# A change to a kernel

A Trainium2 kernel in Tile for eight cores. Each change is traced through the code before it is run; then its result is given, and at the end why.

## The inputs

From the reference program:

~~~python
kernel_name = 'mk_adaln_d1_jaxref_r8_4c51af'
~~~

The reference program's inputs, by name, type and shape, before any split over the cores:

~~~text
L0_attn_x: bfloat16 [1, 2048, 256]
L0_attn_in_proj_w: bfloat16 [1160, 256]
L0_attn_conv_w: bfloat16 [640, 4]
L0_attn_conv_b: bfloat16 [640]
L0_attn_dt_bias: bfloat16 [8]
L0_attn_A_log: bfloat16 [8]
L0_attn_D: bfloat16 [8]
L0_attn_norm_w: bfloat16 [512]
L0_attn_out_proj_w: bfloat16 [256, 512]
L0_ffn_router_w: bfloat16 [256, 64]
L0_ffn_router_bias: bfloat16 [64]
L0_ffn_wg: bfloat16 [64, 256, 64]
L0_ffn_wu: bfloat16 [64, 256, 64]
L0_ffn_wd: bfloat16 [64, 64, 256]
L0_ffn_swg: bfloat16 [2, 256, 256]
L0_ffn_swu: bfloat16 [2, 256, 256]
L0_ffn_swd: bfloat16 [2, 256, 256]
L0_c: bfloat16 [1, 256]
L0_wmod: bfloat16 [256, 1536]
~~~

## The kernel

This version passes the check below.

~~~python
import contextlib
import numpy as np
import ml_dtypes
import concourse.bass as bass
from concourse import mybir
from concourse.libnrt import PhysicalAddress
from concourse.replica_groups import get_dma_mask_from_physical, logical_to_physical_core_id
BF = mybir.dt.bfloat16
F32 = mybir.dt.float32
ACT = mybir.ActivationFunctionType
ALU = mybir.AluOpType
NC8 = 8
ALL = [list(range(NC8))]
def input_shard_spec():
    return {}
def _tables():
    i = np.arange(128)
    ident = np.eye(128, dtype=np.float32)
    U = (i[:, None] > i[None, :]).astype(np.float32)
    V = (i[:, None] <= i[None, :]).astype(np.float32)
    one = np.ones((128, 128), np.float32)
    dup = ident[:, 64:128]
    nhi = i % 16
    dm = (np.arange(16)[None, :] == nhi[:, None]).astype(np.float32)
    cb = np.concatenate([ident, dup, U, V, one, V, dm], axis=1).astype(ml_dtypes.bfloat16)
    core = np.zeros((NC8, 128, 130), np.float32)
    jj = i // 16
    for r in range(NC8):
        core[r, :, 0] = float(r > 0)
        core[r, :, 1] = (jj < r)
        for k in range(NC8):
            core[r, k, 2:130] = ((jj < k) & (k < r))
    return cb, core
def kernel(tc, ins, outs):
    nc = tc.nc
    cb_np, core_np = _tables()
    cb_d = nc.inline_tensor(cb_np, name="k_cb")
    core_d = nc.inline_tensor(core_np, name="k_core")
    out = outs[0]
    x_d = ins["L0_attn_x"]
    pools = []
    def mkpool(**kw):
        p = tc.tile_pool(**kw)
        pools.append(p)
        return p.__enter__()
    cst = mkpool(name="cst", bufs=1)
    wk = mkpool(name="wk", bufs=1)
    act_pool = mkpool(name="actp", bufs=12)
    sg_pool = mkpool(name="sgp", bufs=3)
    ps = mkpool(name="ps", bufs=6, space=bass.MemoryType.PSUM)
    pa = mkpool(name="pa", bufs=1, space=bass.MemoryType.PSUM)
    dr = mkpool(name="dr", bufs=1, space=bass.MemoryType.DRAM)
    def psum(shape, dt=F32):
        return ps.tile(shape, dt, tag="b", name="psb")
    V = nc.vector
    S = nc.scalar
    G = nc.gpsimd
    T = nc.tensor
    def mm(o, l, r, start, stop):
        return T.matmul(o, l, r, start=start, stop=stop)
    SY = nc.sync
    BID = mybir.EngineType
    stack = contextlib.ExitStack()
    stack.enter_context(tc.manual_schedule(engines={BID.PE, BID.DVE, BID.Activation, BID.SP, BID.Pool}))
    S.preload_act_table_set("natural_log_exp_and_others")
    cT = cst.tile([128, 2], BF, name="cT")
    S.dma_start(cT[:], ins["L0_c"][0, :].rearrange("(k p) -> p k", p=128))
    cw = cst.tile([128, 5, 4], BF, name="cw")
    S.dma_start(cw[:], ins["L0_attn_conv_w"][:, :].rearrange("(t p) k -> p t k", p=128))
    cbA = cst.tile([128, 192], BF, name="cbA")
    S.dma_start(cbA[:], cb_d[:, 0:192])
    ident = cbA[:, 0:128]
    identx = cbA[:, 0:192]
    wmod = cst.tile([128, 2, 1536], BF, name="wmod")
    wm_v = ins["L0_wmod"][:, :].rearrange("(k p) m -> p k m", p=128)
    win = cst.tile([128, 9, 256], BF, name="win")
    ipw = ins["L0_attn_in_proj_w"]
    pid = SY.partition_id()
    xt = wk.tile([128, 2, 256], BF, name="xt")
    SY.dma_start(xt[:], x_d[0, bass.ds(pid * 256, 256), :].rearrange("(t p) d -> p t d", p=128))
    xh = wk.tile([4, 256], BF, name="xh")
    SY.dma_start(xh[:], x_d[0, bass.ds((pid * 256 + 2044) % 2048, 4), :])
    SY.dma_start(win[:, 4:9, :], ipw[512:1152, :].rearrange("(t p) d -> p t d", p=128))
    wdtr = cst.tile([8, 256], BF, name="wdtr")
    SY.dma_start(wdtr[:], ipw[1152:1160, :])
    cbB = cst.tile([128, 528], BF, name="cbB")
    SY.dma_start(cbB[:], cb_d[:, 192:720])
    Ub = cbB[:, 0:128]
    Vb = cbB[:, 128:256]
    V1b = cbB[:, 128:384]
    maskG = cbB[:, 128:512]
    dm = cbB[:, 512:528]
    onesb = cbB[:, 256:384]
    SY.dma_start(win[:, 0:4, :], ipw[0:512, :].rearrange("(t p) d -> p t d", p=128))
    core = cst.tile([128, 130], F32, name="core")
    SY.dma_start(core[:], core_d[bass.ds(pid, 1), :, :].rearrange("a p c -> p (a c)"))
    flag = core[:, 0:1]
    valid = core[:, 1:2]
    sel = core[0:8, 2:130]
    SY.dma_start(wmod[:, :, 512:1536], wm_v[:, :, 512:1536])
    wor = cst.tile([128, 2, 512], BF, name="wor")
    SY.dma_start(wor[:], ins["L0_attn_out_proj_w"][:, :].rearrange("(t p) e -> p t e", p=128))
    rw = cst.tile([128, 2, 64], BF, name="rw")
    SY.dma_start(rw[:], ins["L0_ffn_router_w"][:, :].rearrange("(p k) e -> p k e", k=2))
    swg = cst.tile([128, 2, 2, 256], BF, name="swg")
    SY.dma_start(swg[:], ins["L0_ffn_swg"][:, :, :].rearrange("s (p k) h -> p s k h", k=2))
    swu = cst.tile([128, 2, 2, 256], BF, name="swu")
    SY.dma_start(swu[:], ins["L0_ffn_swu"][:, :, :].rearrange("s (p k) h -> p s k h", k=2))
    hv = cst.tile([128, 3, 8], BF, name="hv")
    G.dma_start(hv[:, 1, :], ins["L0_attn_A_log"][:].partition_broadcast(128))
    cbr = cst.tile([1, 640], BF, name="cbr")
    G.dma_start(cbr[:], ins["L0_attn_conv_b"][:].unsqueeze(0))
    G.dma_start(hv[:, 0, :], ins["L0_attn_dt_bias"][:].partition_broadcast(128))
    G.dma_start(wmod[:, :, 0:512], wm_v[:, :, 0:512])
    NCH = 8
    EC = 64 // NCH
    wgs, wus, wds = [], [], []
    for c in range(NCH):
        wgs.append(cst.tile([128, EC, 2, 64], BF, name=f"wg{c}"))
        wus.append(cst.tile([128, EC, 2, 64], BF, name=f"wu{c}"))
        wds.append(cst.tile([128, EC // 2, 256], BF, name=f"wd{c}"))
    def load_gu0(c):
        es = slice(c * EC, (c + 1) * EC)
        return [SY.dma_start(wgs[c][:], ins["L0_ffn_wg"][es, :, :].rearrange("e (p k) f -> p e k f", k=2))]
    def load_gu1(c):
        es = slice(c * EC, (c + 1) * EC)
        return [SY.dma_start(wus[c][:], ins["L0_ffn_wu"][es, :, :].rearrange("e (p k) f -> p e k f", k=2))]
    def load_gu(c):
        return load_gu0(c) + load_gu1(c)
    def load_d(c):
        es = slice(c * EC, (c + 1) * EC)
        return [SY.dma_start(wds[c][:], ins["L0_ffn_wd"][es, :, :].rearrange("(i a) f d -> (a f) i d", a=2))]
    acc = [pa.tile([128, 512], F32, name=f"acc{t}") for t in range(2)]
    warm = cst.tile([128, 512], BF, name="warm")
    V.memset(warm[:], 0.0)
    epsb = cst.tile([128, 2], F32, name="epsb")
    V.memset(epsb[:, 0:1], 1e-5)
    V.memset(epsb[:, 1:2], 1e-6)
    lw = wk.tile([128, 8, 112], BF, name="lw")
    V.memset(lw[:], 0.0)
    def dummy(n, cols=512):
        for _ in range(n):
            mm(acc[1][:, 0:cols], warm[:, 0:128], warm[:, 0:cols], True, True)
    def gated(d, name):
        tc.add_manual_dep(d.ins, name, mybir.DependencyInfo(mybir.DependencyClass.Sync, mybir.DependencyReason.DATA), reason="order")
    recvA = wk.tile([8, 8], F32, name="recvA")
    colA = tc.collective(replica_groups=ALL, shared_outs=[recvA[:]], sems=1)
    ccA = colA.__enter__()
    dummy(9)
    csl = cst.tile([128, 4, 2], F32, name="csl")
    S.activation(csl[:, 0, :], cT[:], ACT.Exp, scale=-1.0)
    V.tensor_scalar_add(csl[:, 1, :], csl[:, 0, :], 1.0)
    V.reciprocal(csl[:, 2, :], csl[:, 1, :])
    cs = cst.tile([128, 2], BF, name="cs")
    V.tensor_mul(cs[:], csl[:, 2, :], cT[:])
    csb = cst.tile([128, 2, 128], BF, name="csb")
    md = cst.tile([128, 12], F32, name="md")
    mdp = cst.tile([128, 4], F32, name="mdp")
    def modmm(m, mps):
        sec = m // 2
        for k in range(2):
            if sec in (3, 4):
                l = wmod[:, k, sec * 256 + (m % 2):(sec + 1) * 256:2]
            else:
                l = wmod[:, k, m * 128:(m + 1) * 128]
            mm(mps[:, m:m + 1], l, cs[:, k:k + 1], k == 0, k == 1)
    dg = cst.tile([128, 4, 4, 128], BF, name="dg")
    dgx = cst.tile([128, 4, 192], BF, name="dgx")
    cwf = cst.tile([128, 5, 4], F32, name="cwf")
    def mkdg(eng, ft, k):
        o, i = (dg[:, ft, k, :], ident) if ft < 4 else (dgx[:, k, :], identx)
        if eng is S:
            S.mul(o, i, cwf[:, ft, k:k + 1])
        else:
            eng.tensor_scalar_mul(o, i, cwf[:, ft, k:k + 1])
    V.tensor_copy(cwf[:], cw[:])
    for k in range(4):
        mkdg(V, 0, k)
    for k in range(4):
        mkdg(S, 1, k)
    for ft in (2, 3):
        for k in range(4):
            mkdg(G, ft, k)
    G.dma_start(hv[:, 2, :], ins["L0_attn_D"][:].partition_broadcast(128))
    nwT = cst.tile([128, 4], BF, name="nwT")
    G.dma_start(nwT[:], ins["L0_attn_norm_w"][:].rearrange("(t p) -> p t", p=128))
    rb = cst.tile([128, 64], BF, name="rb")
    G.dma_start(rb[:], ins["L0_ffn_router_bias"][:].partition_broadcast(128))
    G.tensor_copy(csb[:], cs[:].unsqueeze(2).to_broadcast([128, 2, 128]))
    An = cst.tile([128, 8], F32, name="An")
    S.activation(An[:], hv[:, 1, :], ACT.Exp)
    z = wk.tile([128, 2, 256], BF, name="z")
    zh = wk.tile([4, 256], BF, name="zh")
    st1 = wk.tile([128, 3, 6], F32, name="st1")
    ag1 = wk.tile([128, 3, 4], F32, name="ag1")
    winT = cst.tile([128, 2, 1160], BF, name="winT")
    wtp = [psum([128, 640], BF) for _ in range(2)]
    dummy(1)
    for kd in (1, 0):
        p = wtp[kd]
        for j, t in enumerate(range(4, 9)):
            T.transpose(p[:, j * 128:(j + 1) * 128], win[:, t, kd * 128:(kd + 1) * 128], ident)
    dummy(1)
    wdp = psum([128, 2, 8], BF)
    for kd in range(2):
        T.transpose(wdp[:, kd, :], wdtr[:, kd * 128:(kd + 1) * 128], ident[0:8, 0:8])
    V.bn_stats(st1[:, 0, :], xt[:, 0, :])
    V.bn_stats(st1[:, 1, :], xt[:, 1, :])
    V.bn_aggr(ag1[:, 0, 0:2], st1[:, 0, :])
    V.bn_aggr(ag1[:, 1, 0:2], st1[:, 1, :])
    V.bn_stats(st1[0:4, 2, :], xh[:])
    V.bn_aggr(ag1[0:4, 2, 0:2], st1[0:4, 2, :])
    S.activation(ag1[:, 0:2, 2], ag1[:, 0:2, 1], ACT.Ln, bias=epsb[:, 0:1])
    S.activation(ag1[:, 0:2, 3], ag1[:, 0:2, 2], ACT.Exp, scale=-0.5)
    S.activation(ag1[0:4, 2, 2:3], ag1[0:4, 2, 1:2], ACT.Ln, bias=epsb[0:4, 0:1])
    S.activation(ag1[0:4, 2, 3:4], ag1[0:4, 2, 2:3], ACT.Exp, scale=-0.5)
    V.tensor_copy(winT[:, 1, 512:1152], wtp[1][:])
    for t in range(2):
        V.tensor_scalar(z[:, t, :], xt[:, t, :], ag1[:, t, 0:1], ag1[:, t, 3:4], ALU.subtract, ALU.mult)
    V.tensor_scalar(zh[:], xh[:], ag1[0:4, 2, 0:1], ag1[0:4, 2, 3:4], ALU.subtract, ALU.mult)
    S.copy(winT[:, 0, 512:1152], wtp[0][:])
    onesr = cbB[0:1, 256:384]
    hT = wk.tile([128, 2, 260], BF, name="hT")
    mps = psum([128, 12])
    for m in range(4):
        modmm(m, mps)
    dummy(1)
    hp_ = [psum([128, 260], BF) for _ in range(2)]
    for t in range(2):
        for kd in range(2):
            T.transpose(hp_[kd][:, 4 + t * 128:4 + (t + 1) * 128], z[:, t, kd * 128:(kd + 1) * 128], ident)
    for kd in range(2):
        T.transpose(hp_[kd][:, 0:4], zh[:, kd * 128:(kd + 1) * 128], ident[0:4, 0:4])
    for t in range(2):
        if t:
            dummy(1)
        mm(acc[t][:], onesr, cbr[:, 0:512], True, False)
    V.tensor_scalar_add(mdp[:, 0:2], mps[:, 2:4], 1.0)
    V.tensor_copy(md[:, 0:4], mps[:, 0:4])
    V.tensor_copy(winT[:, :, 1152:1160], wdp[:])
    V.tensor_scalar(hT[:, 0, 0:260], hp_[0][:, 0:260], mdp[:, 0:1], md[:, 0:1], ALU.mult, ALU.add)
    S.activation(hT[:, 1, 0:260], hp_[1][:, 0:260], ACT.Identity, bias=md[:, 1:2], scale=mdp[:, 1:2])
    dps = psum([128, 2, 8])
    for t in range(2):
        for kd in range(2):
            mm(dps[:, t, :], hT[:, kd, 4 + t * 128:4 + (t + 1) * 128], winT[:, kd, 1152:1160], kd == 0, False)
        mm(dps[:, t, :], onesr, hv[0:1, 0, :], False, True)
    ub = wk.tile([128, 5, 260], BF, name="ub")
    up = {}
    def umm(ft):
        p = psum([128, 260])
        for kd in range(2):
            mm(p[:, 0:259], winT[:, kd, 512 + ft * 128:512 + (ft + 1) * 128], hT[:, kd, 1:260], kd == 0, kd == 1)
        up[ft] = p
    def uev(ft, eng):
        (S.copy if eng is S else V.tensor_copy)(ub[:, ft, 0:259], up[ft][:, 0:259])
    for ft in range(5):
        umm(ft)
    gate_p = []
    def gateT(kd):
        p = psum([128, 512], BF)
        for t in range(4):
            T.transpose(p[:, t * 128:(t + 1) * 128], win[:, t, kd * 128:(kd + 1) * 128], ident)
        gate_p.append(p)
    gateT(0)
    dtw = wk.tile([128, 6, 2, 8], F32, name="dtw")
    aH = wk.tile([128, 2, 8], BF, name="aH")
    S.activation(dtw[:, 1], dps[:], ACT.Abs)
    S.activation(dtw[:, 2], dtw[:, 1], ACT.Exp, scale=-1.0)
    S.activation(dtw[:, 3], dtw[:, 2], ACT.Ln, bias=1.0)
    for k in range(4):
        mkdg(V, 4, k)
    V.scalar_tensor_tensor(dtw[:, 4], dps[:], 0.0, dtw[:, 3], ALU.max, ALU.add)
    V.scalar_tensor_tensor(aH[:, 1::-1, :], dtw[:, 4], -1.0, An[:].unsqueeze(1).to_broadcast([128, 2, 8]), ALU.mult, ALU.mult)
    dt = dtw[:, 4]
    abf = aH[:, 1::-1, :]
    uev(0, S)
    uev(1, S)
    uev(2, S)
    uev(3, V)
    uev(4, V)
    def convx(t, fts):
        for ft in fts:
            for k in range(4):
                mm(acc[t][:, ft * 128:(ft + 1) * 128], ub[:, ft, t * 128 + k:t * 128 + k + 128], dg[:, ft, k, :], False, k == 3 and ft == 3)
    xs = wk.tile([128, 2, 512], BF, name="xs")
    xd = wk.tile([128, 2, 512], BF, name="xd")
    Bs = wk.tile([128, 2, 64], BF, name="Bs")
    eps_ = psum([128, 26])
    aHf = aH[:].rearrange("p a h -> p (a h)")
    mm(eps_[:, 0:16], Ub, aHf[:, 0:16], True, False)
    mm(eps_[:, 8:16], onesb, aHf[:, 0:8], False, False)
    mm(eps_[:, 16:24], onesb, aHf[:, 0:8], False, False)
    mm(eps_[:, 16:24], onesb, aHf[:, 8:16], False, False)
    for hh in range(2):
        mm(eps_[hh * 64:(hh + 1) * 64, 24:25], cbr[0:1, 576:640], onesr[:, 0:1], False, True)
    wE = wk.tile([128, 2, 2, 8], F32, name="wE")
    atot = wk.tile([1, 8], F32, name="atot")
    S.activation(wE[:, 0], eps_[:, 0:16].rearrange("p (a h) -> p a h", a=2), ACT.Exp)
    S.copy(atot[:], eps_[0:1, 16:24])
    gateT(1)
    S.preload_act_table_set("silu_and_others")
    (sA,) = ccA.sems
    iA = ccA.remote_dma_broadcast_einops(recvA[:], atot[:], remote_sem=sA, repeat="R p c -> S (R p) c")
    ccA.wait_inc(sA, iA, acquire=[recvA[:]])
    colA.__exit__(None, None, None)
    V.tensor_scalar_mul(ub[:, :, 0:3], ub[:, :, 0:3], flag)
    wgi = V.tensor_mul(wE[:, 1, ::-1, :], wE[:, 0], dt[:, ::-1, :])
    wgt = wE[:, 1]
    aU = wk.tile([128, 2, 8, 128], BF, name="aU")
    def mkaU(E, t):
        E.tensor_mul(aU[:, t], Ub.unsqueeze(1).to_broadcast([128, 8, 128]), abf[:, t, :].unsqueeze(2).to_broadcast([128, 8, 128]))
    mkaU(G, 0)
    V.tensor_copy(winT[:, 0, 0:512], gate_p[0][:])
    V.tensor_copy(winT[:, 1, 0:512], gate_p[1][:])
    convx(1, (0, 1, 2, 3))
    pB = psum([128, 2, 64])
    for t in range(2):
        for k in range(4):
            mm(pB[:, t, :], ub[:, 4, t * 128 + k:t * 128 + k + 128], dgx[:, k, 0:64], k == 0, False)
        mm(pB[:, t, :], onesr, cbr[:, 512:576], False, True)
    convx(0, (0, 1, 2, 3))
    def silux(t, hf):
        c = slice(hf * 256, hf * 256 + 256)
        S.activation(xs[:, t, c], acc[t][:, c], ACT.Silu)
    def mkxd(t, hf):
        c = slice(hf * 256, hf * 256 + 256)
        V.tensor_mul(xd[:, t, c].rearrange("p (h q) -> p h q", h=4), xs[:, t, c].rearrange("p (h q) -> p h q", h=4),
                     wgt[:, t, hf * 4:hf * 4 + 4].unsqueeze(2).to_broadcast([128, 4, 64]))
    cbC = cst.tile([128, 1], F32, name="cbC")
    V.tensor_copy(cbC[:], eps_[:, 24:25])
    dmv = cst.tile([128, 16], BF, name="dmv")
    V.tensor_scalar_mul(dmv[:], dm, valid)
    mkaU(V, 1)
    silux(1, 0)
    silux(1, 1)
    mkxd(1, 0)
    mkxd(1, 1)
    pC = psum([128, 256])
    for k in range(4):
        mm(pC[:], dgx[:, k, 64:192], ub[:, 4, k:k + 256], k == 0, k == 3)
    sg = wk.tile([128, 4, 256], BF, name="sg")
    sg_p = []
    for i2 in range(2):
        p = psum([128, 2, 256])
        for i in range(2):
            ft = i2 * 2 + i
            for kd in range(2):
                mm(p[:, i, :], winT[:, kd, ft * 128:(ft + 1) * 128], hT[:, kd, 4:260], kd == 0, kd == 1)
        sg_p.append(p)
    S.activation(Bs[:], pB[:], ACT.Silu)
    silux(0, 0)
    silux(0, 1)
    mkxd(0, 0)
    mkxd(0, 1)
    CT = wk.tile([128, 256], BF, name="CT")
    BT = wk.tile([64, 256], BF, name="BT")
    S.activation(CT[:], pC[:], ACT.Silu, bias=cbC[:, 0:1])
    for i2 in range(2):
        S.activation(sg[:, i2 * 2:i2 * 2 + 2, :], sg_p[i2][:], ACT.Silu)
    S.preload_act_table_set("natural_log_exp_and_others")
    mps2 = psum([128, 12])
    for m in range(4, 10):
        modmm(m, mps2)
    xdt = wk.tile([128, 2, 512], BF, name="xdt")
    xD = wk.tile([128, 2, 512], BF, name="xD")
    def mkx(o, t, w):
        G.tensor_mul(o[:, t, :].rearrange("p (h q) -> p h q", h=8), xs[:, t, :].rearrange("p (h q) -> p h q", h=8),
                     w.unsqueeze(2).to_broadcast([128, 8, 64]))
    mkx(xdt, 1, dt[:, 1, :])
    mkx(xD, 1, hv[:, 2, :])
    recvS = wk.tile([128, 4, 512], BF, name="recvS")
    colS = tc.collective(replica_groups=ALL, shared_outs=[recvS[:]], sems=1)
    ccS = colS.__enter__()
    mkx(xdt, 0, dt[:, 0, :])
    sp = psum([64, 512])
    for t in (1, 0):
        for hf in range(2):
            c = slice(hf * 256, hf * 256 + 256)
            mm(sp[:, c], Bs[:, t, :], xd[:, t, c], t == 1 and hf == 0, t == 0 and hf == 1)
    pBT = psum([64, 256], BF)
    for t in range(2):
        T.transpose(pBT[:, t * 128:(t + 1) * 128], Bs[:, t, :], ident)
    st_sb = wk.tile([64, 512], BF, name="st_sb")
    ev = V.tensor_copy(st_sb[:], sp[:])
    (sS,) = ccS.sems
    iS = ccS.remote_dma_broadcast_einops(recvS[:], st_sb[:], remote_sem=sS, repeat="R (b a) c -> S (R a) b c", sizes={"a": 16})
    ccS.wait_inc(sS, iS, acquire=[recvS[:]])
    colS.__exit__(None, None, None)
    swd = cst.tile([128, 4, 256], BF, name="swd")
    stream = []
    def push(ds, after=None):
        for d in ds:
            if len(stream) >= 3:
                gated(d, stream[-3].ins.name)
            if after is not None:
                gated(d, after.ins.name)
                after = None
            stream.append(d)
    push(load_gu(0), wgi)
    push(load_gu(1), ev)
    push([SY.dma_start(swd[:], ins["L0_ffn_swd"][:, :, :].rearrange("s (q p) d -> p (s q) d", p=128))])
    for c in range(2, NCH):
        push(load_gu(c))
        push(load_d(c - 2))
    for c in range(NCH - 2, NCH):
        push(load_d(c))
    V.tensor_copy(BT[:], pBT[:])
    mkx(xD, 0, hv[:, 2, :])
    wps = psum([128, 8])
    mm(wps[:], sel, recvA[:], True, True)
    wx = wk.tile([128, 8], F32, name="wx")
    S.activation(wx[:], wps[:], ACT.Exp)
    L0 = wk.tile([128, 8, 256], BF, name="L0")
    L1 = wk.tile([128, 8, 128], BF, name="L1")
    M0 = wk.tile([128, 8, 256], BF, name="M0")
    M1 = wk.tile([128, 8, 128], BF, name="M1")
    sdo = wk.tile([128, 4, 256], BF, name="sdo")
    Cp = wk.tile([128, 4, 256], BF, name="Cp")
    for i2 in range(2):
        p = psum([128, 2, 256])
        for j in range(2):
            i = i2 * 2 + j
            for hh in range(2):
                q = slice(hh * 64, (hh + 1) * 64)
                h = 2 * i + hh
                mm(p[q, j, :], abf[:, 0, h:h + 1].to_broadcast([128, 64]), V1b, True, False)
                mm(p[q, j, 128:256], abf[:, 1, h:h + 1].to_broadcast([128, 64]), Vb, False, True)
        S.activation(sdo[:, i2 * 2:i2 * 2 + 2, :], p[:], ACT.Exp)
    nwf = cst.tile([128, 4], F32, name="nwf")
    G.tensor_copy(nwf[:], nwT[:])
    gp = psum([128, 384])
    mm(gp[:, 0:256], BT[:, 0:128], CT[0:64, :], True, True)
    mm(gp[:, 256:384], BT[:, 128:256], CT[0:64, 128:256], True, True)
    Gm = wk.tile([128, 384], BF, name="Gm")
    V.tensor_mul(Gm[:], gp[:], maskG)
    V.tensor_copy(md[:, 4:10], mps2[:, 4:10])
    V.tensor_scalar_add(mdp[:, 2:4], md[:, 8:10], 1.0)
    ga = cst.tile([128, 3, 2], F32, name="ga")
    def clampg(o, t0, t1, src):
        V.tensor_scalar(t0, src, 0.0, 0.5, ALU.is_ge, ALU.subtract)
        V.scalar_tensor_tensor(t1, src, -1.0, src, ALU.mult, ALU.max)
        V.tensor_scalar(t1, t1, 0.25, 2.0, ALU.max, ALU.mult)
        V.tensor_mul(o, t0, t1)
    clampg(ga[:, 2, :], ga[:, 0, :], ga[:, 1, :], md[:, 4:6])
    dga = cst.tile([128, 2, 128], BF, name="dga")
    for kh in range(2):
        V.tensor_scalar_mul(dga[:, kh, :], ident, ga[:, 2, kh:kh + 1])
    V.tensor_mul(lw[:, :, 48:64], dmv[:].unsqueeze(1).to_broadcast([128, 8, 16]), wx[:].unsqueeze(2).to_broadcast([128, 8, 16]))
    for t in range(2):
        ts_ = slice(t * 128, (t + 1) * 128)
        G.tensor_mul(Cp[:, :, ts_], sdo[:, :, ts_], CT[:, ts_].unsqueeze(1).to_broadcast([128, 4, 128]))
    for hp in range(4):
        p = psum([128, 2, 256])
        for j in range(2):
            h = hp * 2 + j
            mm(p[:, j, :], aU[:, 0, h, :], V1b, True, False)
            mm(p[:, j, 128:256], abf[:, 1, h:h + 1].to_broadcast([128, 128]), Vb, False, True)
        S.activation(L0[:, hp * 2:hp * 2 + 2, :], p[:], ACT.Exp)
        if hp % 2:
            c = slice(hp * 2 - 2, hp * 2 + 2)
            V.tensor_mul(M0[:, c], L0[:, c], Gm[:, 0:256].unsqueeze(1).to_broadcast([128, 4, 256]))
    yps = [psum([128, 4, 128]) for _ in range(2)]
    sin_p = psum([128, 4, 64])
    sin = wk.tile([128, 4, 64], BF, name="sin")
    yf = wk.tile([128, 2, 4, 128], BF, name="yf")
    ysq = wk.tile([128, 2, 4, 128], BF, name="ysq")
    l1p = []
    for hq in range(2):
        p = psum([128, 4, 128])
        for j in range(4):
            mm(p[:, j, :], aU[:, 1, hq * 4 + j, :], Vb, True, True)
        S.activation(L1[:, hq * 4:hq * 4 + 4, :], p[:], ACT.Exp)
    woT = cst.tile([128, 4, 256], BF, name="woT")
    for i in range(4):
        for b in range(4):
            for hh in range(2):
                h = 2 * i + hh
                mm(sin_p[hh * 64:hh * 64 + 64, i, :], lw[:, h, 48 - b * 16:112 - b * 16], recvS[:, b, h * 64:(h + 1) * 64], b == 0, b == 3)
    V.tensor_copy(sin[:], sin_p[:])
    for t in range(2):
        for i in range(4):
            mm(yps[t][:, i, :], xD[:, t, i * 128:(i + 1) * 128], ident, i == 0, False)
    def ydiag(t, s_, m_):
        for i in range(4):
            for hh in range(2):
                h = i * 2 + hh
                mm(yps[t][hh * 64:(hh + 1) * 64, i, :], xdt[:, s_, h * 64:(h + 1) * 64], m_(h), False, False)
    def yoff(t):
        for i in range(4):
            for hh in range(2):
                q = slice(hh * 64, (hh + 1) * 64)
                mm(yps[t][q, i, :], sin[q, i, :], Cp[q, i, t * 128:(t + 1) * 128], False, i == 3)
    ydiag(0, 0, lambda h: M0[:, h, 0:128])
    yoff(0)
    wop = []
    for e2 in range(2):
        p = psum([128, 2, 256])
        for j in range(2):
            for kh in range(2):
                mm(p[:, j, kh * 128:(kh + 1) * 128], wor[:, kh, (e2 * 2 + j) * 128:(e2 * 2 + j + 1) * 128], dga[:, kh, :], j == 0 and kh == 0, j == 1 and kh == 1)
        wop.append(p)
    for e2 in range(2):
        for j in range(2):
            S.mul(woT[:, e2 * 2 + j, :], wop[e2][:, j, :], nwf[:, e2 * 2 + j:e2 * 2 + j + 1])
    for hq in range(2):
        c = slice(hq * 4, hq * 4 + 4)
        V.tensor_mul(M1[:, c], L1[:, c], Gm[:, 256:384].unsqueeze(1).to_broadcast([128, 4, 128]))
    V.tensor_mul(yf[:, 0], yps[0][:], sg[:, :, 0:128])
    V.tensor_mul(ysq[:, 0], yf[:, 0], yf[:, 0])
    ydiag(1, 0, lambda h: M0[:, h, 128:256])
    yoff_first = False
    ydiag(1, 1, lambda h: M1[:, h, :])
    yoff(1)
    V.tensor_mul(yf[:, 1], yps[1][:], sg[:, :, 128:256])
    V.tensor_mul(ysq[:, 1], yf[:, 1], yf[:, 1])
    z2 = wk.tile([128, 2, 256], BF, name="z2")
    rr = wk.tile([128, 2, 2], F32, name="rr")
    onec = onesb[:, 0:1]
    h2T = wk.tile([128, 2, 256], BF, name="h2T")
    st2 = wk.tile([128, 2, 6], F32, name="st2")
    ag2 = wk.tile([128, 2, 4], F32, name="ag2")
    x1 = wk.tile([128, 2, 256], F32, name="x1")
    op = [psum([128, 256]) for _ in range(2)]
    vps = [psum([128, 2]) for _ in range(2)]
    def vsum(t):
        for i in range(4):
            mm(vps[t][:, 0:1], ysq[:, t, i, :], onec, i == 0, i == 3)
    def oproj(t):
        for i in range(4):
            mm(op[t][:], yf[:, t, i, :], woT[:, i, :], i == 0, i == 3)
    def rstd(t):
        S.activation(rr[:, 0, t:t + 1], vps[t][:, 0:1], ACT.Ln, bias=epsb[:, 1:2], scale=1.0 / 512)
        S.activation(rr[:, 1, t:t + 1], rr[:, 0, t:t + 1], ACT.Exp, scale=-0.5)
    for t in range(2):
        vsum(t)
        oproj(t)
        rstd(t)
    def res(t):
        V.scalar_tensor_tensor(x1[:, t, :], op[t][:], rr[:, 1, t:t + 1], xt[:, t, :], ALU.mult, ALU.add)
    def rstd2(t):
        V.bn_aggr(ag2[:, t, 0:2], st2[:, t, :])
        S.activation(ag2[:, t, 2:3], ag2[:, t, 1:2], ACT.Ln, bias=epsb[:, 0:1])
        S.activation(ag2[:, t, 3:4], ag2[:, t, 2:3], ACT.Exp, scale=-0.5)
    res(0)
    V.bn_stats(st2[:, 0, :], x1[:, 0, :])
    res(1)
    rstd2(0)
    V.bn_stats(st2[:, 1, :], x1[:, 1, :])
    rstd2(1)
    for t in range(2):
        V.tensor_scalar(z2[:, t, :], x1[:, t, :], ag2[:, t, 0:1], ag2[:, t, 3:4], ALU.subtract, ALU.mult)
    dummy(8)
    h2p = [psum([128, 256], BF) for _ in range(2)]
    lps = [psum([128, 64]) for _ in range(2)]
    lb = [wk.tile([128, 4, 64], F32, name=f"lb{t}") for t in range(2)]
    sm = [wk.tile([128, 16], F32, name=f"sm{t}") for t in range(2)]
    cm = [wk.tile([128, 64], BF, name=f"cm{t}") for t in range(2)]
    for t in range(2):
        ts_ = slice(t * 128, (t + 1) * 128)
        for k in range(2):
            T.transpose(h2p[t][:, k * 128:(k + 1) * 128], z2[:, t, k::2], ident)
        dummy(1)
        V.tensor_scalar(h2T[:, 0, ts_], h2p[t][:, 0:128], mdp[:, 2:3], md[:, 6:7], ALU.mult, ALU.add)
        h2ev = S.activation(h2T[:, 1, ts_], h2p[t][:, 128:256], ACT.Identity, bias=md[:, 7:8], scale=mdp[:, 3:4])
    for t in range(2):
        ts_ = slice(t * 128, (t + 1) * 128)
        for k in range(2):
            mm(lps[t][:], h2T[:, k, ts_], rw[:, k, :], k == 0, k == 1)
        V.reduce_max(sm[t][:, 9:10], lps[t][:], axis=mybir.AxisListType.X, negate=True)
        S.activation(lb[t][:, 1, :], lps[t][:], ACT.Exp, bias=sm[t][:, 9:10])
    combT = wk.tile([64, 256], BF, name="combT")
    comb_d = dr.tile([64, 256], BF, name="comb_d")
    cbts = [wk.tile([128, 8, 256], BF, name=f"cbt{c}") for c in range(4)]
    NG = 18
    LAG = 8
    acts = {}
    pgu = {}
    def gu_mm(g):
        pg = psum([128, 2, 256])
        pu = psum([128, 2, 256])
        for (pp, sw, ws) in ((pg, swg, wgs), (pu, swu, wus)):
            for m in range(2):
                for k in range(2):
                    if g < 2:
                        for a in range(2):
                            mm(pp[a * 64:(a + 1) * 64, m, :], sw[:, g, k, m * 128 + a * 64:m * 128 + (a + 1) * 64], h2T[:, k, :], k == 0, k == 1)
                    else:
                        i = (g - 2) * 2 + m
                        c, r = divmod(i, EC // 2)
                        for a in range(2):
                            mm(pp[a * 64:(a + 1) * 64, m, :], ws[c][:, 2 * r + a, k, :], h2T[:, k, :], k == 0, k == 1)
        pgu[g] = (pg, pu)
    def gu_ew(g):
        pg, pu = pgu.pop(g)
        sgt = sg_pool.tile([128, 2, 256], BF, name="sgt")
        S.activation(sgt[:], pg[:], ACT.Silu)
        at = act_pool.tile([128, 2, 256], BF, name="at")
        V.tensor_mul(at[:], sgt[:], pu[:])
        acts[g] = at
    def scale(g):
        if g >= 2:
            at = acts[g]
            a2 = act_pool.tile([128, 2, 256], BF, name="a2", tag="a2", bufs=9)
            c, r = divmod((g - 2) * 2, 8)
            V.tensor_mul(a2[:], at[:], cbts[c][:, r:r + 2, :])
            acts[g] = a2
    def down(g, ts):
        at = acts[g]
        for t in ts:
            for m in range(2):
                if g < 2:
                    r = swd[:, g * 2 + m, :]
                else:
                    i = (g - 2) * 2 + m
                    c, q = divmod(i, EC // 2)
                    r = wds[c][:, q, :]
                for a in range(2):
                    mm(acc[t][a * 64:(a + 1) * 64, 0:256], at[:, m, t * 128 + a * 64:t * 128 + (a + 1) * 64], r, g == 0 and m == 0, g == NG - 1 and m == 1)
    gu_mm(0)
    gu_mm(1)
    for t in range(2):
        V.tensor_add(lb[t][:, 0, :], lps[t][:], rb[:])
        V.max(sm[t][:, 0:8], lb[t][:, 0, :])
    S.preload_act_table_set("silu_and_others")
    def combine(t):
        V.scalar_tensor_tensor(lb[t][:, 2, :], lb[t][:, 0, :], sm[t][:, 3:4], lb[t][:, 1, :], ALU.is_ge, ALU.mult, accum_out=sm[t][:, 10:11])
        V.reciprocal(sm[t][:, 11:12], sm[t][:, 10:11])
        V.tensor_scalar_mul(cm[t][:], lb[t][:, 2, :], sm[t][:, 11:12])
    combine(0)
    combine(1)
    gu_ew(0)
    gu_ew(1)
    gu_mm(2)
    cps = psum([64, 256], BF)
    for t in range(2):
        T.transpose(cps[:, t * 128:(t + 1) * 128], cm[t][:], ident)
    V.tensor_copy(combT[:], cps[:])
    G.dma_start(comb_d[:], combT[:])
    cv = comb_d[:, :].rearrange("(i a) t -> a i t", a=2)
    for c in range(4):
        for a in range(2):
            G.dma_start(cbts[c][a * 64:(a + 1) * 64, :, :], cv[a, c * 8:(c + 1) * 8, :].unsqueeze(0).to_broadcast([64, 8, 256]))
    gu_ew(2)
    gb = cst.tile([128, 4, 256], F32, name="gb")
    gath = wk.tile([128, 2, 8, 256], BF, name="gath")
    for r in range(8):
        gated(G.memset(gath[:, :, r, :], 0.0), h2ev.ins.name)
    for b in range(1, NG // 2):
        g0 = 2 * b
        if b > 1:
            gu_mm(g0)
        gu_mm(g0 + 1)
        dn = [g for g in (g0 - LAG, g0 - LAG + 1) if g >= 0]
        for g in dn:
            scale(g)
        if b == NG // 2 - 1:
            for g in range(NG - LAG, NG - LAG + 3):
                scale(g)
        if b > 1:
            gu_ew(g0)
        gu_ew(g0 + 1)
        for g in dn:
            down(g, (0, 1))
        if b == 2:
            gps = psum([128, 256])
            for k in range(2):
                mm(gps[:], csb[:, k, :], wmod[:, k, 1280:1536], k == 0, k == 1)
            V.tensor_copy(gb[:, 3, :], gps[:])
        if b == 3:
            clampg(gb[:, 2, :], gb[:, 0, :], gb[:, 1, :], gb[:, 3, :])
    rest = range(NG - LAG, NG)
    for g in range(NG - LAG + 3, NG):
        scale(g)
    o2 = [wk.tile([128, 256], BF, name=f"o2_{t}") for t in range(2)]
    of = wk.tile([128, 2, 256], F32, name="of")
    ov = out[0, :, :].rearrange("(r t p) d -> p t r d", r=8, p=128)
    def fin(t):
        V.tensor_mul(of[:, t, :], acc[t][:, 0:256], gb[:, 2, :])
        V.tensor_add(o2[t][:], of[:, t, :], x1[:, t, :])
    for g in rest:
        down(g, (0,))
    fin(0)
    for g in rest:
        down(g, (1,))
    fin(1)
    with tc.collective(replica_groups=ALL, shared_outs=[gath[:]], sems=2) as c2:
        for t in range(2):
            s2 = c2.sems[t]
            for arm in tc.SwitchCoreId([mybir.EngineType.Pool], n=128):
                r = arm.logical % 8
                base = arm.logical - r
                if r == 0:
                    tot = 0
                    for q in range(1, 8):
                        sp_ = logical_to_physical_core_id(base + q, 0)
                        tot += bin(get_dma_mask_from_physical(sp_, arm.pa.phys)).count("1")
                    if t == 0:
                        c2.wait_entry_barrier(synchronizes=[gath[:]])
                    c2.wait_inc(s2, tot, acquire=[gath[:, t]])
                else:
                    dphys = logical_to_physical_core_id(base, 0)
                    dpa = PhysicalAddress.from_phys(dphys)
                    mask = get_dma_mask_from_physical(arm.pa.phys, dphys)
                    c2.remote_dma(gath[:, t, r, :], o2[t][:], remote_sem=s2,
                                  pid=dpa.pnc, routing_id=dpa.rid, dma_engine_mask=mask)
    for t in range(2):
        nc.sync.dma_start(ov[:, t, 0], o2[t][:])
        nc.sync.dma_start(ov[:, t, 1:8], gath[:, t, 1:8])
    stack.close()
    for p in reversed(pools):
        p.__exit__(None, None, None)
~~~

## The check

Each version is built for the chip and then run in the instruction-level simulator with its race detector on. The run must end, and the outputs must be finite and agree with the reference within bounds. A version can fail by a data race, a semaphore race, a deadlock, NaN or inf, wrong values, a read of memory that it has not written, or a refusal by the build. The simulator fills memory that was never written with NaN and refuses most reads of bytes that still belong to an earlier tile. Tile gives a tile its slot at its first write; tiles of one tag take their slots in the order in which the code first writes them, while other ready work may be reordered; a deadlock over slots is found when the kernel is built. The race detector takes semaphore waits and drains, with what follows from them, as order. Queue order serves between TensorE's matmuls and transposes, except in the row-tile case below; on another engine it does not order a compute instruction's write after an earlier compute instruction's read, whatever the distance. It also counts as data races, when nothing orders them, two engines on one PSUM bank and 32-partition quadrant, reads included; two matmuls from different row tiles of one tiling mode into one bank and quadrant; and two Pool instructions in which different Q7 cores both read or both write the same 16 partitions, the cores being counted from each operand's start partition. A wait on an engine's compute instruction covers its earlier compute instructions. Most reads of SBUF or PSUM bytes last written under another tensor's name are refused, padding included.

## Change 1, to the kernel above

~~~diff
--- before.py
+++ after.py
@@ -398,8 +398,9 @@
                 after = None
             stream.append(d)
     push(load_gu(0), wgi)
-    push(load_gu(1), ev)
     push([SY.dma_start(swd[:], ins["L0_ffn_swd"][:, :, :].rearrange("s (q p) d -> p (s q) d", p=128))])
+    push(load_gu0(1))
+    push(load_gu1(1), ev)
     for c in range(2, NCH):
         push(load_gu(c))
         push(load_d(c - 2))
@@ -460,6 +461,9 @@
         if hp % 2:
             c = slice(hp * 2 - 2, hp * 2 + 2)
             V.tensor_mul(M0[:, c], L0[:, c], Gm[:, 0:256].unsqueeze(1).to_broadcast([128, 4, 256]))
+    gath = wk.tile([128, 2, 8, 256], BF, name="gath")
+    for r in range(8):
+        G.memset(gath[:, :, r, :], 0.0)
     yps = [psum([128, 4, 128]) for _ in range(2)]
     sin_p = psum([128, 4, 64])
     sin = wk.tile([128, 4, 64], BF, name="sin")
@@ -472,6 +476,16 @@
             mm(p[:, j, :], aU[:, 1, hq * 4 + j, :], Vb, True, True)
         S.activation(L1[:, hq * 4:hq * 4 + 4, :], p[:], ACT.Exp)
     woT = cst.tile([128, 4, 256], BF, name="woT")
+    wop = []
+    for e2 in range(2):
+        p = acc[e2][:].rearrange("p (j c) -> p j c", j=2)
+        for j in range(2):
+            for kh in range(2):
+                mm(p[:, j, kh * 128:(kh + 1) * 128], wor[:, kh, (e2 * 2 + j) * 128:(e2 * 2 + j + 1) * 128], dga[:, kh, :], j == 0 and kh == 0, j == 1 and kh == 1)
+        wop.append(p)
+    for e2 in range(2):
+        for j in range(2):
+            S.mul(woT[:, e2 * 2 + j, :], wop[e2][:, j, :], nwf[:, e2 * 2 + j:e2 * 2 + j + 1])
     for i in range(4):
         for b in range(4):
             for hh in range(2):
@@ -480,7 +494,8 @@
     V.tensor_copy(sin[:], sin_p[:])
     for t in range(2):
         for i in range(4):
-            mm(yps[t][:, i, :], xD[:, t, i * 128:(i + 1) * 128], ident, i == 0, False)
+            for a in range(2):
+                mm(yps[t][a * 64:(a + 1) * 64, i, :], xD[:, t, i * 128 + a * 64:i * 128 + (a + 1) * 64], ident, i == 0, False)
     def ydiag(t, s_, m_):
         for i in range(4):
             for hh in range(2):
@@ -491,29 +506,6 @@
             for hh in range(2):
                 q = slice(hh * 64, (hh + 1) * 64)
                 mm(yps[t][q, i, :], sin[q, i, :], Cp[q, i, t * 128:(t + 1) * 128], False, i == 3)
-    ydiag(0, 0, lambda h: M0[:, h, 0:128])
-    yoff(0)
-    wop = []
-    for e2 in range(2):
-        p = psum([128, 2, 256])
-        for j in range(2):
-            for kh in range(2):
-                mm(p[:, j, kh * 128:(kh + 1) * 128], wor[:, kh, (e2 * 2 + j) * 128:(e2 * 2 + j + 1) * 128], dga[:, kh, :], j == 0 and kh == 0, j == 1 and kh == 1)
-        wop.append(p)
-    for e2 in range(2):
-        for j in range(2):
-            S.mul(woT[:, e2 * 2 + j, :], wop[e2][:, j, :], nwf[:, e2 * 2 + j:e2 * 2 + j + 1])
-    for hq in range(2):
-        c = slice(hq * 4, hq * 4 + 4)
-        V.tensor_mul(M1[:, c], L1[:, c], Gm[:, 256:384].unsqueeze(1).to_broadcast([128, 4, 128]))
-    V.tensor_mul(yf[:, 0], yps[0][:], sg[:, :, 0:128])
-    V.tensor_mul(ysq[:, 0], yf[:, 0], yf[:, 0])
-    ydiag(1, 0, lambda h: M0[:, h, 128:256])
-    yoff_first = False
-    ydiag(1, 1, lambda h: M1[:, h, :])
-    yoff(1)
-    V.tensor_mul(yf[:, 1], yps[1][:], sg[:, :, 128:256])
-    V.tensor_mul(ysq[:, 1], yf[:, 1], yf[:, 1])
     z2 = wk.tile([128, 2, 256], BF, name="z2")
     rr = wk.tile([128, 2, 2], F32, name="rr")
     onec = onesb[:, 0:1]
@@ -521,54 +513,83 @@
     st2 = wk.tile([128, 2, 6], F32, name="st2")
     ag2 = wk.tile([128, 2, 4], F32, name="ag2")
     x1 = wk.tile([128, 2, 256], F32, name="x1")
-    op = [psum([128, 256]) for _ in range(2)]
-    vps = [psum([128, 2]) for _ in range(2)]
+    gb = cst.tile([128, 4, 256], F32, name="gb")
     def vsum(t):
         for i in range(4):
-            mm(vps[t][:, 0:1], ysq[:, t, i, :], onec, i == 0, i == 3)
+            for a in range(2):
+                q = slice(a * 64, (a + 1) * 64)
+                mm(acc[t][q, 320:321], ysq[:, t, i, q], onec, i == 0, i == 3)
     def oproj(t):
         for i in range(4):
-            mm(op[t][:], yf[:, t, i, :], woT[:, i, :], i == 0, i == 3)
+            for a in range(2):
+                q = slice(a * 64, (a + 1) * 64)
+                mm(op[t][q, :], yf[:, t, i, q], woT[:, i, :], i == 0, i == 3)
     def rstd(t):
-        S.activation(rr[:, 0, t:t + 1], vps[t][:, 0:1], ACT.Ln, bias=epsb[:, 1:2], scale=1.0 / 512)
+        S.activation(rr[:, 0, t:t + 1], acc[t][:, 320:321], ACT.Ln, bias=epsb[:, 1:2], scale=1.0 / 512)
         S.activation(rr[:, 1, t:t + 1], rr[:, 0, t:t + 1], ACT.Exp, scale=-0.5)
-    for t in range(2):
-        vsum(t)
-        oproj(t)
-        rstd(t)
     def res(t):
         V.scalar_tensor_tensor(x1[:, t, :], op[t][:], rr[:, 1, t:t + 1], xt[:, t, :], ALU.mult, ALU.add)
+        V.bn_stats(st2[:, t, :], x1[:, t, :])
+        V.bn_aggr(ag2[:, t, 0:2], st2[:, t, :])
     def rstd2(t):
-        V.bn_aggr(ag2[:, t, 0:2], st2[:, t, :])
         S.activation(ag2[:, t, 2:3], ag2[:, t, 1:2], ACT.Ln, bias=epsb[:, 0:1])
         S.activation(ag2[:, t, 3:4], ag2[:, t, 2:3], ACT.Exp, scale=-0.5)
-    res(0)
-    V.bn_stats(st2[:, 0, :], x1[:, 0, :])
-    res(1)
-    rstd2(0)
-    V.bn_stats(st2[:, 1, :], x1[:, 1, :])
-    rstd2(1)
-    for t in range(2):
+    def mkz(t):
         V.tensor_scalar(z2[:, t, :], x1[:, t, :], ag2[:, t, 0:1], ag2[:, t, 3:4], ALU.subtract, ALU.mult)
-    dummy(8)
+    def trz(t):
+        for k in range(2):
+            T.transpose(h2p[t][:, k * 128:(k + 1) * 128], z2[:, t, k::2], ident)
+    def logits(t):
+        for k in range(2):
+            for a in range(2):
+                q = slice(a * 64, (a + 1) * 64)
+                mm(acc[t][q, 256:320], h2T[:, k, t * 128 + a * 64:t * 128 + (a + 1) * 64], rw[:, k, :], k == 0, k == 1)
+    def expl(t):
+        V.reduce_max(sm[t][:, 9:10], acc[t][:, 256:320], axis=mybir.AxisListType.X, negate=True)
+        S.activation(lb[t][:, 1, :], acc[t][:, 256:320], ACT.Exp, bias=sm[t][:, 9:10])
+    def idle(n):
+        for _ in range(n):
+            mm(acc[1][:, 0:256], warm[:, 0:128], warm[:, 0:256], True, True)
+    ydiag(0, 0, lambda h: M0[:, h, 0:128])
+    yoff(0)
+    ydiag(1, 0, lambda h: M0[:, h, 128:256])
+    for hq in range(2):
+        c = slice(hq * 4, hq * 4 + 4)
+        V.tensor_mul(M1[:, c], L1[:, c], Gm[:, 256:384].unsqueeze(1).to_broadcast([128, 4, 128]))
+    V.tensor_mul(yf[:, 0], yps[0][:], sg[:, :, 0:128])
+    V.tensor_mul(ysq[:, 0], yf[:, 0], yf[:, 0])
+    ydiag(1, 1, lambda h: M1[:, h, :])
+    yoff(1)
+    op = [psum([128, 256]) for _ in range(2)]
+    oproj(0)
+    vsum(0)
+    V.tensor_mul(yf[:, 1], yps[1][:], sg[:, :, 128:256])
+    V.tensor_mul(ysq[:, 1], yf[:, 1], yf[:, 1])
+    oproj(1)
+    vsum(1)
+    rstd(0)
+    rstd(1)
     h2p = [psum([128, 256], BF) for _ in range(2)]
-    lps = [psum([128, 64]) for _ in range(2)]
     lb = [wk.tile([128, 4, 64], F32, name=f"lb{t}") for t in range(2)]
     sm = [wk.tile([128, 16], F32, name=f"sm{t}") for t in range(2)]
     cm = [wk.tile([128, 64], BF, name=f"cm{t}") for t in range(2)]
-    for t in range(2):
-        ts_ = slice(t * 128, (t + 1) * 128)
-        for k in range(2):
-            T.transpose(h2p[t][:, k * 128:(k + 1) * 128], z2[:, t, k::2], ident)
-        dummy(1)
-        V.tensor_scalar(h2T[:, 0, ts_], h2p[t][:, 0:128], mdp[:, 2:3], md[:, 6:7], ALU.mult, ALU.add)
-        h2ev = S.activation(h2T[:, 1, ts_], h2p[t][:, 128:256], ACT.Identity, bias=md[:, 7:8], scale=mdp[:, 3:4])
-    for t in range(2):
-        ts_ = slice(t * 128, (t + 1) * 128)
-        for k in range(2):
-            mm(lps[t][:], h2T[:, k, ts_], rw[:, k, :], k == 0, k == 1)
-        V.reduce_max(sm[t][:, 9:10], lps[t][:], axis=mybir.AxisListType.X, negate=True)
-        S.activation(lb[t][:, 1, :], lps[t][:], ACT.Exp, bias=sm[t][:, 9:10])
+    res(0)
+    V.scalar_tensor_tensor(x1[:, 1, :], op[1][:], rr[:, 1, 1:2], xt[:, 1, :], ALU.mult, ALU.add)
+    rstd2(0)
+    mkz(0)
+    V.bn_stats(st2[:, 1, :], x1[:, 1, :])
+    V.bn_aggr(ag2[:, 1, 0:2], st2[:, 1, :])
+    rstd2(1)
+    for k in range(2):
+        mm(acc[0][:, 0:256], csb[:, k, :], wmod[:, k, 1280:1536], k == 0, k == 1)
+    idle(5)
+    trz(0)
+    idle(1)
+    V.tensor_scalar(h2T[:, 0, 0:128], h2p[0][:, 0:128], mdp[:, 2:3], md[:, 6:7], ALU.mult, ALU.add)
+    V.tensor_scalar(h2T[:, 1, 0:128], h2p[0][:, 128:256], mdp[:, 3:4], md[:, 7:8], ALU.mult, ALU.add)
+    mkz(1)
+    S.copy(gb[:, 3, :], acc[0][:, 0:256])
+    logits(0)
     combT = wk.tile([64, 256], BF, name="combT")
     comb_d = dr.tile([64, 256], BF, name="comb_d")
     cbts = [wk.tile([128, 8, 256], BF, name=f"cbt{c}") for c in range(4)]
@@ -576,21 +597,24 @@
     LAG = 8
     acts = {}
     pgu = {}
-    def gu_mm(g):
-        pg = psum([128, 2, 256])
-        pu = psum([128, 2, 256])
+    def gu_mm(g, ts=(0, 256)):
+        if g not in pgu:
+            if g == 3:
+                pgu[g] = tuple(acc[t][:].rearrange("p (m c) -> p m c", m=2) for t in range(2))
+            else:
+                pgu[g] = (psum([128, 2, 256]), psum([128, 2, 256]))
+        pg, pu = pgu[g]
+        c_ = slice(*ts)
         for (pp, sw, ws) in ((pg, swg, wgs), (pu, swu, wus)):
             for m in range(2):
                 for k in range(2):
-                    if g < 2:
-                        for a in range(2):
-                            mm(pp[a * 64:(a + 1) * 64, m, :], sw[:, g, k, m * 128 + a * 64:m * 128 + (a + 1) * 64], h2T[:, k, :], k == 0, k == 1)
-                    else:
-                        i = (g - 2) * 2 + m
-                        c, r = divmod(i, EC // 2)
-                        for a in range(2):
-                            mm(pp[a * 64:(a + 1) * 64, m, :], ws[c][:, 2 * r + a, k, :], h2T[:, k, :], k == 0, k == 1)
-        pgu[g] = (pg, pu)
+                    for a in range(2):
+                        if g < 2:
+                            l = sw[:, g, k, m * 128 + a * 64:m * 128 + (a + 1) * 64]
+                        else:
+                            c, r = divmod((g - 2) * 2 + m, EC // 2)
+                            l = ws[c][:, 2 * r + a, k, :]
+                        mm(pp[a * 64:(a + 1) * 64, m, c_], l, h2T[:, k, c_], k == 0, k == 1)
     def gu_ew(g):
         pg, pu = pgu.pop(g)
         sgt = sg_pool.tile([128, 2, 256], BF, name="sgt")
@@ -617,39 +641,53 @@
                     r = wds[c][:, q, :]
                 for a in range(2):
                     mm(acc[t][a * 64:(a + 1) * 64, 0:256], at[:, m, t * 128 + a * 64:t * 128 + (a + 1) * 64], r, g == 0 and m == 0, g == NG - 1 and m == 1)
-    gu_mm(0)
-    gu_mm(1)
-    for t in range(2):
-        V.tensor_add(lb[t][:, 0, :], lps[t][:], rb[:])
+    gu_mm(0, (0, 128))
+    gu_mm(1, (0, 128))
+    trz(1)
+    V.tensor_scalar(h2T[:, 0, 128:256], h2p[1][:, 0:128], mdp[:, 2:3], md[:, 6:7], ALU.mult, ALU.add)
+    S.activation(h2T[:, 1, 128:256], h2p[1][:, 128:256], ACT.Identity, bias=md[:, 7:8], scale=mdp[:, 3:4])
+    expl(0)
+    gu_mm(0, (128, 256))
+    gu_mm(1, (128, 256))
+    logits(1)
+    expl(1)
+    S.preload_act_table_set("silu_and_others")
+    def top(t):
+        V.tensor_add(lb[t][:, 0, :], acc[t][:, 256:320], rb[:])
         V.max(sm[t][:, 0:8], lb[t][:, 0, :])
-    S.preload_act_table_set("silu_and_others")
     def combine(t):
         V.scalar_tensor_tensor(lb[t][:, 2, :], lb[t][:, 0, :], sm[t][:, 3:4], lb[t][:, 1, :], ALU.is_ge, ALU.mult, accum_out=sm[t][:, 10:11])
         V.reciprocal(sm[t][:, 11:12], sm[t][:, 10:11])
         V.tensor_scalar_mul(cm[t][:], lb[t][:, 2, :], sm[t][:, 11:12])
-    combine(0)
-    combine(1)
+    for t in range(2):
+        top(t)
+    for t in range(2):
+        combine(t)
+    gu_mm(2)
+    gu_mm(3)
     gu_ew(0)
     gu_ew(1)
-    gu_mm(2)
     cps = psum([64, 256], BF)
     for t in range(2):
         T.transpose(cps[:, t * 128:(t + 1) * 128], cm[t][:], ident)
     V.tensor_copy(combT[:], cps[:])
     G.dma_start(comb_d[:], combT[:])
     cv = comb_d[:, :].rearrange("(i a) t -> a i t", a=2)
+    gu_ew(2)
+    clampg(gb[:, 2, :], gb[:, 0, :], gb[:, 1, :], gb[:, 3, :])
+    gu_ew(3)
+    def pre(E, w):
+        E.tensor_mul(w[:], w[:], gb[:, 2, :].unsqueeze(1).to_broadcast([128, 4, 256]))
+    pre(G, swd)
     for c in range(4):
         for a in range(2):
             G.dma_start(cbts[c][a * 64:(a + 1) * 64, :, :], cv[a, c * 8:(c + 1) * 8, :].unsqueeze(0).to_broadcast([64, 8, 256]))
-    gu_ew(2)
-    gb = cst.tile([128, 4, 256], F32, name="gb")
-    gath = wk.tile([128, 2, 8, 256], BF, name="gath")
-    for r in range(8):
-        gated(G.memset(gath[:, :, r, :], 0.0), h2ev.ins.name)
-    for b in range(1, NG // 2):
+        pre(G, wds[c])
+    pre(G, wds[4])
+    pre(G, wds[5])
+    for b in range(2, NG // 2):
         g0 = 2 * b
-        if b > 1:
-            gu_mm(g0)
+        gu_mm(g0)
         gu_mm(g0 + 1)
         dn = [g for g in (g0 - LAG, g0 - LAG + 1) if g >= 0]
         for g in dn:
@@ -657,27 +695,21 @@
         if b == NG // 2 - 1:
             for g in range(NG - LAG, NG - LAG + 3):
                 scale(g)
-        if b > 1:
-            gu_ew(g0)
+        gu_ew(g0)
         gu_ew(g0 + 1)
         for g in dn:
             down(g, (0, 1))
-        if b == 2:
-            gps = psum([128, 256])
-            for k in range(2):
-                mm(gps[:], csb[:, k, :], wmod[:, k, 1280:1536], k == 0, k == 1)
-            V.tensor_copy(gb[:, 3, :], gps[:])
-        if b == 3:
-            clampg(gb[:, 2, :], gb[:, 0, :], gb[:, 1, :], gb[:, 3, :])
     rest = range(NG - LAG, NG)
     for g in range(NG - LAG + 3, NG):
         scale(g)
+        if g == NG - 4:
+            pre(V, wds[6])
+        if g == NG - 2:
+            pre(V, wds[7])
     o2 = [wk.tile([128, 256], BF, name=f"o2_{t}") for t in range(2)]
-    of = wk.tile([128, 2, 256], F32, name="of")
     ov = out[0, :, :].rearrange("(r t p) d -> p t r d", r=8, p=128)
     def fin(t):
-        V.tensor_mul(of[:, t, :], acc[t][:, 0:256], gb[:, 2, :])
-        V.tensor_add(o2[t][:], of[:, t, :], x1[:, t, :])
+        V.tensor_add(o2[t][:], acc[t][:, 0:256], x1[:, t, :])
     for g in rest:
         down(g, (0,))
     fin(0)
~~~

### Trace

1. Hunks in order.
 - Weight stream: `swd` moves ahead of chunk 1, and `ev` now gates `load_gu1(1)`.
 - `gath` and its eight memsets move up and lose their gate on `h2ev`.
 - `wop` moves from two `ps` tiles to views of `acc[0]` and `acc[1]`.
 - The `xD` matmuls split into 64-column halves.
 - `vps` becomes `acc[t][:, 320:321]`, `lps` becomes `acc[t][:, 256:320]`, and the gate product goes to `acc[0][:, 0:256]`.
 - The mid section is reordered. `gu_mm` takes a token range, and g = 3 uses both `acc` banks.
 - `pre` multiplies `swd` and `wds` by the gate in place. `of` and the multiply in `fin` go. The loop starts at b = 2.

2. Stream. `load_gu(0)` puts in 2 entries and `swd` is the third, with no gate. `load_gu0(1)` meets len 3 and waits on wg0. `load_gu1(1)` meets len 4 and waits on wu0 and on `ev`. Every gate points at an instruction already issued in the code, and `ev` needs only `sp`. No backward edge arises.

3. `gath`. Does losing the gate let a memset land after remote data? The peers write inside `c2`, which opens with `shared_outs=[gath[:]]` later in the code than the memsets. All eight start at partition 0 and write different r. The output reads `gath[:, t, 1:8]`, so other ranks still read written bytes.

4. `wop` in `acc`. The last earlier readers are the `silux` activations, well before. In one bank, `start` holds only for j = 0, kh = 0. The other three pieces find clear bits and overwrite disjoint 128-column ranges: 4 × 128 = 512 columns, the full bank. `dga`, `nwf` and `wor` all have writers above. The views are indexed `wop[e2][:, j, :]`, as other sliced operands are.

5. `yps` halves. Two starts now occur per bank, i = 0 with a = 0 and with a = 1. Could the second clear the first's bits? The Trainium skill's PSUM page bounds the cleared region by the quadrants written: a = 0 covers quadrants 0–1, a = 1 covers 2–3. For i = 1..3 the bits are clear and the data is overwritten. `ydiag` and `yoff` then add. `yoff` uses K = 64 row tiles, but hh = 0 writes only partitions 0–63 and hh = 1 only 64–127, so two row tiles never meet in a quadrant.

6. `vsum` and later users of `acc`. Sequence on `acc[0]`: S.mul of `wop`; `vsum(0)` at column 320; `rstd(0)` read by S; gate product in 0:256; `S.copy(gb[:, 3, :], ...)`; `logits(0)` in 256:320; `reduce_max`, Exp and `top(0)` reads; `gu_mm(3)`; Silu; `down`. On `acc[1]`: `wop`, `vsum(1)`, `rstd(1)`, `idle`, `logits(1)`, its reads, `gu_mm(3)`, `V.tensor_mul` on `pu`, `down`. No accumulation group is open in a quadrant when another starts there: `vsum` ends at i = 3, logits at k = 1, and the gate product at k = 1. A later start clears bits but keeps data, so `idle` cannot disturb column 320 or 256:320.

7. Do engines meet in one bank there? PE `logits(0)` against `S.copy` uses disjoint columns of one bank. Tile serialises same-bank accesses of two engines within a tensor, and `acc[0]` is one tensor even through a rearranged view. Exp(0) on S and `top(0)` on V are both reads; the same bank rule orders them. In `gu_ew(3)` S reads `acc[0]` and V reads `acc[1]`, which are different banks.

8. `logits` is consumed before `gu_mm(3)` overwrites 256:512: `top(0)` and `top(1)` stand above `gu_mm(3)`. The order closes that.

9. `gu_mm` halves. First trip: `gu_mm(0, (0, 128))` reads `h2T[:, k, 0:128]`, written by the two V instructions for t = 0. The second half reads 128:256, after V and S write it from `h2p[1]`. Its start clears bits over columns 0:128, but that group ended at k = 1, so the data stays. `gu_ew(0)` reads all 512 columns only after both halves, so no unwritten PSUM is read.

10. Slots of tag "b", six. First-write order: l1p tiles, `sin_p`, `yps` 0 and 1, `op` 0 and 1, `h2p[0]`, pg0, pu0, pg1, pu1, `h2p[1]`, pg2, pu2, `cps`. At pg2 the live tiles are the four of g = 0, 1 and `h2p[1]`; pg2 is the sixth. pu2 needs `h2p[1]` back, whose V and S readers stand earlier and need nothing later from PE. Even waiting for pg0 instead is harmless: Silu(0) needs only finished matmuls. `cps` follows `gu_ew(0)` and `gu_ew(1)`. No cycle.

11. `at` has 12 slots: `at` for g = 12 is written at b = 6, and `down(0)` ran at b = 4. `a2` has 9: `scale(17)` needs the slot of g = 8, whose `down` is at b = 8, ahead of it in the code.

12. `pre` coverage. `down` g = 0, 1 reads `swd`, scaled on Pool before the loop. For g = 2..13, c = (2(g−2)+m)//4 gives 0..5, all scaled on Pool. g = 14 gives i = 24, c = 6, and g = 16 gives c = 7; V scales these in the tail loop before any `down` of `rest`. Each chunk is scaled exactly once. Could Pool stall into a cycle? `cbts[1]` queues behind `pre(G, wds[0])`, which waits on a load gated only by other loads and early instructions. `gb[:, 2, :]` comes from `clampg` on V, placed after `gu_ew(2)` and needing no `cbts`. It closes.

13. Values. The gate is per output column, and `csb` broadcasts it to every partition, so scaling rows of wd equals scaling the sum. One extra bf16 rounding per weight is small. Pool touches only SBUF here. `fin` has one PSUM input. The operands of `pre` start at partition 0.

14. Names: `h2ev`, `lps`, `vps` and `of` have no reader left. `h2p`, `sm`, `lb` and `gb` are created before the calls that use them. SBUF shrinks by `of`.

15. No fault stands. The riskiest access is `gu_mm(3)` reusing both `acc` banks between routing reads and `down`. The order `top` before `gu_mm(3)`, and `gu_ew(3)` before b = 4's `down(0)` with its start at g == 0, closes it. The version is expected to pass; the residual risk lies in bank ordering through views and in rounding.

Verdict before the run: it passes the check (chance of passing: 84 in 100).

### Result

The version passed the check.

## Why change 1 passed

A near version read memory that it had not written, or went out of bounds:

~~~text
concourse.bass_interp.WorkerFailure: Worker process crashed during simulation: 1 (exit code 1), 2 (exit code 1), 3 (exit code 1), 4 (exit code 1), 5 (exit code 1), 6 (exit code 1), 7 (exit code 1), 8 (exit code 1)
Worker 1 raised RuntimeError: Attempt to read data for psum tensor psb_770 (id: 41) accessed memory that's potentially conflicting with
- psb_730 (line 54, id: 39)
(The other workers' errors are in this exception's `raised`, and on stderr.)
~~~

From that version to this one:

~~~diff
--- before.py
+++ after.py
@@ -591,7 +591,4 @@
     S.copy(gb[:, 3, :], acc[0][:, 0:256])
     logits(0)
-    V.tensor_scalar(h2T[:, 0, 128:256], h2p[1][:, 0:128], mdp[:, 2:3], md[:, 6:7], ALU.mult, ALU.add)
-    S.activation(h2T[:, 1, 128:256], h2p[1][:, 128:256], ACT.Identity, bias=md[:, 7:8], scale=mdp[:, 3:4])
-    expl(0)
     combT = wk.tile([64, 256], BF, name="combT")
     comb_d = dr.tile([64, 256], BF, name="comb_d")
@@ -648,4 +645,7 @@
     gu_mm(1, (0, 128))
     trz(1)
+    V.tensor_scalar(h2T[:, 0, 128:256], h2p[1][:, 0:128], mdp[:, 2:3], md[:, 6:7], ALU.mult, ALU.add)
+    S.activation(h2T[:, 1, 128:256], h2p[1][:, 128:256], ACT.Identity, bias=md[:, 7:8], scale=mdp[:, 3:4])
+    expl(0)
     gu_mm(0, (128, 256))
     gu_mm(1, (128, 256))
~~~

The easiest place to break is the read of `h2p[1]`. In this version `trz(1)` follows the first halves `gu_mm(0, (0, 128))` and `gu_mm(1, (0, 128))`, and only then do `V.tensor_scalar(h2T[:, 0, 128:256], h2p[1][:, 0:128], ...)` and `S.activation(h2T[:, 1, 128:256], h2p[1][:, 128:256], ...)` read the tile. `trz(1)` is its only writer, so both reads follow its first write.

The near version issued those two reads right after `logits(0)`, before `trz(1)`. The deciding rule comes from the stated check: a tile gets its slot at its first write, and most reads of bytes that still belong to an earlier tile are refused. Its message reports a read of `psb_770` that conflicts with `psb_730`. Both are tiles from `psum()`, whose name is `psb`. The message does not say which they are, but the lines that moved read only one `psb` tile, so `psb_770` is `h2p[1]`, and `psb_730` is an earlier tile whose bytes it met.

`expl(0)` moved as well, but it reads `acc[0]`, which is not named `psb` and was already written by `logits(0)`. The second-half products `gu_mm(0, (128, 256))` and `gu_mm(1, (128, 256))` still follow the `h2T` writes.

On a chip. No chip run of this version is shown, and a pass in the simulator leaves that open.

The trace in hindsight. The step nearest the decisive place is 10: its first-write order puts `h2p[1]` after pu1, which is where `trz(1)` stands, and the step sets its readers before pu2. Step 9 adds that columns 128:256 are read "after V and S write it from `h2p[1]`". Neither step tests outright that `trz(1)` precedes those two reads, the one point where the near version failed. The recounts hold: `scale(17)` takes the slot of g = 8, chunks 0 to 5 are scaled on Pool and 6 and 7 on V. The run settles, for the simulator, the doubts in step 15 about bank order through the `acc` views and about rounding.

To carry over. When a change moves a PSUM tile's reads across the helper call that first writes it, find that first write by name and confirm it comes earlier in the code than every read of the tile.
